# A change to a kernel

A Trainium2 kernel in Tile for eight cores. Each change is traced through the code before it is run; then its result is given, and at the end why.

## The inputs

From the reference program:

~~~python
kernel_name = 'mk_prb_d1_jaxref_r8_fab4a4'
_drawn_inputs = setup_float32
def setup_float32(seed: int=0):
    np.random.seed(seed)
    _w = jnp.asarray
    def _L0_attn_setup():
        import jax, jax.numpy as jnp
        import numpy as np
        EPS = 1e-08
        GROUPS = 128
        def log_g(x):
            return jnp.where(x >= 0, jnp.log(jax.nn.relu(x) + 0.5 + EPS), -jax.nn.softplus(-x) + EPS)
        def grouped_linear(x, W):
            B, S, D = x.shape
            G = W.shape[0]
            xg = x.reshape(B, S, G, D // G)
            y = jnp.einsum('bsgi,goi->bsgo', xg, W)
            return y.reshape(B, S, -1)
        def parallel_scan_log(log_coeffs, log_values):
            a_star = jnp.cumsum(log_coeffs + EPS, axis=1)
            log_h0_plus_b_star = jax.lax.cumlogsumexp(log_values - a_star, axis=1)
            return jnp.exp(a_star + log_h0_plus_b_star)
        key = jax.random.key(0)
        k_x, k_f, k_i, k_h = jax.random.split(key, 4)
        B, S, D, H = (4, 1024, 128, 128)
        din_g, dout_g = (D // GROUPS, H // GROUPS)
        fan_in = din_g
        bound = 1.0 / np.sqrt(fan_in)
        x_t = jax.random.normal(k_x, (B, S, D), dtype=jnp.float32)
        Wf = jax.random.uniform(k_f, (GROUPS, dout_g, din_g), jnp.float32, -bound, bound)
        Wi = jax.random.uniform(k_i, (GROUPS, dout_g, din_g), jnp.float32, -bound, bound)
        Wh = jax.random.uniform(k_h, (GROUPS, dout_g, din_g), jnp.float32, -bound, bound)
        return {'x_t': x_t, 'Wf': Wf, 'Wi': Wi, 'Wh': Wh}
    _L0_attn_in = _L0_attn_setup()
    def _L0_ffn_setup():
        import jax, jax.numpy as jnp
        import numpy as np
        TOP_K = 2
        key = jax.random.key(0)
        ks = jax.random.split(key, 5)
        B, T, D, F, E = (4, 256, 128, 512, 8)
        s = 0.02
        return {'x': jax.random.normal(ks[0], (B, T, D), jnp.float32), 'gate_w': jax.random.normal(ks[1], (D, E), jnp.float32) * s, 'w1': jax.random.normal(ks[2], (E, D, F), jnp.float32) * s, 'w3': jax.random.normal(ks[3], (E, D, F), jnp.float32) * s, 'w2': jax.random.normal(ks[4], (E, F, D), jnp.float32) * s}
    _L0_ffn_in = _L0_ffn_setup()
    _d = {'L0_attn_x_t': _L0_attn_in['x_t'], 'L0_attn_Wf': _L0_attn_in['Wf'], 'L0_attn_Wi': _L0_attn_in['Wi'], 'L0_attn_Wh': _L0_attn_in['Wh'], 'L0_ffn_gate_w': _L0_ffn_in['gate_w'], 'L0_ffn_w1': _L0_ffn_in['w1'], 'L0_ffn_w3': _L0_ffn_in['w3'], 'L0_ffn_w2': _L0_ffn_in['w2']}
    _x0 = _d['L0_attn_x_t']
    _d['L0_attn_x_t'] = jax.random.normal(jax.random.fold_in(jax.random.key(0), 1), (8, 256, 128), dtype=_x0.dtype)
    del _x0
    return _d
def setup_float32(seed=0):
    import zlib
    import numpy as np
    out = dict(_drawn_inputs(seed))
    spreads = {}
    factors = {'L0_ffn_gate_w': 8.0,
     'L0_ffn_w1': 8.0,
     'L0_ffn_w3': 8.0,
     'L0_ffn_w2': 8.0,
     'L0_attn_Wf': 6.197,
     'L0_attn_Wi': 5.353}
    for name, (base, spread) in spreads.items():
        noise = np.random.default_rng([zlib.crc32(name.encode()), seed]).standard_normal(out[name].shape)
        drawn = base * np.exp(spread * noise) if base else spread * noise
        out[name] = jnp.asarray(drawn.astype(out[name].dtype))
    for name, factor in factors.items():
        out[name] = (out[name] * factor).astype(out[name].dtype)
    return out
def setup_inputs():
    return {k: jnp.asarray(v).astype(jnp.bfloat16) for k, v in setup_float32(0).items()}
~~~

## The kernel

This version passes the check below.

~~~python
import concourse.bass as bass
import concourse.tile as tile
from concourse import mybir
from concourse import replica_groups as rg
from concourse.libnrt import PhysicalAddress
FP32 = mybir.dt.float32
BF16 = mybir.dt.bfloat16
ALU = mybir.AluOpType
ACTF = mybir.ActivationFunctionType
AX = mybir.AxisListType
ET = mybir.EngineType
B, S, D, E, F = 8, 256, 128, 8, 512
LN_EPS = 1e-5
EPS = 1e-8
C = 96
def input_shard_spec():
    return {"L0_attn_x_t": (("core_a", "core_b", "hbm"), None, None)}
def kernel(tc, ins, outs):
    nc = tc.nc
    with (
        tc.tile_pool(name="const", bufs=1) as cp,
        tc.tile_pool(name="work", bufs=1) as wp,
        tc.tile_pool(name="rot", bufs=4) as rp,
        tc.tile_pool(name="ps_m", bufs=2, space=bass.MemoryType.PSUM) as ps_m,
        tc.tile_pool(name="ps_1", bufs=2, space=bass.MemoryType.PSUM) as ps_1,
        tc.tile_pool(name="ps_3", bufs=2, space=bass.MemoryType.PSUM) as ps_3,
        tc.tile_pool(name="ps_y", bufs=1, space=bass.MemoryType.PSUM) as ps_y,
        tc.tile_pool(name="ps_o", bufs=1, space=bass.MemoryType.PSUM) as ps_o,
    ):
        body(tc, nc, ins, outs[0], cp, wp, rp, ps_m, ps_1, ps_3, ps_y, ps_o)
def body(tc, nc, ins, out, cp, wp, rp, ps_m, ps_1, ps_3, ps_y, ps_o):
    x = ins["L0_attn_x_t"]
    V, A, G, T = nc.vector, nc.scalar, nc.gpsimd, nc.tensor
    ordered = tc.manual_schedule(engines={ET.PE, ET.Activation, ET.DVE, ET.Pool, ET.SP})
    ordered.__enter__()
    x_sb = cp.tile([128, 2, D], BF16, name="x_sb")
    nc.sync.dma_start(out=x_sb[:], in_=x[0].rearrange("(p j) d -> p j d", j=2))
    g_sb = cp.tile([128, E], BF16, name="g_sb")
    A.dma_start(out=g_sb[:], in_=ins["L0_ffn_gate_w"][:, :])
    A.preload_act_table_set("natural_log_exp_and_others")
    wb = cp.tile([128, 2], BF16, name="wb")
    wa = cp.tile([128, 4], FP32, name="wa")
    wn = cp.tile([128, 1], FP32, name="wn")
    A.dma_start(out=wb[:, 0:1], in_=ins["L0_attn_Wf"].rearrange("g o i -> g (o i)"))
    nc.sync.dma_start(out=wb[:, 1:2], in_=ins["L0_attn_Wi"].rearrange("g o i -> g (o i)"))
    G.dma_start(out=wa[:, 2:3], in_=ins["L0_attn_Wh"].rearrange("g o i -> g (o i)"))
    w1 = cp.tile([128, E, F], BF16, name="w1")
    w3 = cp.tile([128, E, F], BF16, name="w3")
    w2 = cp.tile([128, E, 4, D], BF16, name="w2")
    for e0 in range(0, E, 2):
        sl = slice(e0, e0 + 2)
        nc.sync.dma_start(out=w1[:, sl, :], in_=ins["L0_ffn_w1"][sl].rearrange("e d f -> d e f"))
        nc.sync.dma_start(out=w3[:, sl, :], in_=ins["L0_ffn_w3"][sl].rearrange("e d f -> d e f"))
        nc.sync.dma_start(
            out=w2[:, sl, :, :], in_=ins["L0_ffn_w2"][sl].rearrange("e (p c) d -> p e c d", c=4)
        )
    warm = cp.tile([128, 512], BF16, name="warm")
    V.memset(warm[:], 0.0)
    ones = cp.tile([128, 128], BF16, name="ones")
    V.memset(ones[:], 1.0)
    eps_c = cp.tile([128, 1], FP32, name="eps_c")
    V.memset(eps_c[:], LN_EPS)
    rep = cp.tile([128, 2, 8], FP32, name="rep")
    V.memset(rep[:], 3.0e38)
    every = cp.tile([128, 8, S], BF16, name="every")
    V.memset(every[:], 0.0)
    ident = cp.tile([128, 128], BF16, name="ident")
    G.memset(ident[:], 0.0)
    G.affine_select(
        out=ident[:], in_=ident[:], compare_op=ALU.not_equal, fill=1.0,
        base=0, pattern=[[-1, 128]], channel_multiplier=1,
    )
    upper = cp.tile([128, 128], BF16, name="upper")
    G.affine_select(
        out=upper[:], in_=ones[:], compare_op=ALU.is_ge, fill=0.0,
        base=0, pattern=[[1, 128]], channel_multiplier=-1,
    )
    slot_i = cp.tile([128, C], mybir.dt.int32, name="slot_i")
    G.iota(slot_i[:], pattern=[[1, C]], base=1, channel_multiplier=0)
    slot = cp.tile([128, C], BF16, name="slot")
    G.tensor_copy(out=slot[:], in_=slot_i[:])
    cc_cm = tc.collective(
        replica_groups=[list(range(8))], shared_outs=[every[:]], sems=1
    )
    cc = cc_cm.__enter__()
    def warmup(k, w=512):
        wps = ps_1.tile([128, 512], FP32, name="wps", tag="h1")
        for _ in range(k):
            T.matmul(wps[:, :w], lhsT=warm[:, :128], rhs=warm[:, :w], start=True, stop=True)
    warmup(4)
    st = wp.tile([128, 2, 6], FP32, name="st")
    mv = wp.tile([128, 2, 2], FP32, name="mv")
    for j in range(2):
        V.bn_stats(out=st[:, j, :], in_=x_sb[:, j, :])
    for j in range(2):
        V.bn_aggr(out=mv[:, j, :], in_=st[:, j, :])
    xT_ps = ps_m.tile([128, 2, 128], BF16, name="xT_ps", tag="m")
    for j in range(2):
        T.transpose(xT_ps[:, j, :], x_sb[:, j, :], ident[:])
    lg_ps = ps_m.tile([128, 3, E], FP32, name="lg_ps", tag="m")
    T.matmul(lg_ps[:, 2, :], lhsT=ones[:], rhs=g_sb[:], start=True, stop=True)
    o_ps = ps_o.tile([128, 2, D], FP32, name="o_ps")
    T.matmul(o_ps[:], lhsT=ident[:], rhs=x_sb[:], start=True, stop=False, skip_group_check=True)
    warmup(1)
    warmup(1, 192)
    xT = wp.tile([128, 2, 128], BF16, name="xT")
    A.copy(out=xT[:], in_=xT_ps[:])
    gc = wp.tile([128, E], FP32, name="gc")
    V.scalar_tensor_tensor(
        out=gc[:], in0=lg_ps[:, 2, :], scalar=-1.0 / D, in1=g_sb[:], op0=ALU.mult, op1=ALU.add
    )
    rstd = wp.tile([128, 2], FP32, name="rstd")
    lnv = wp.tile([128, 2], FP32, name="lnv")
    A.activation(out=lnv[:], in_=mv[:, :, 1], func=ACTF.Ln, bias=eps_c[:])
    A.activation(out=rstd[:], in_=lnv[:], func=ACTF.Exp, scale=-0.5)
    G.tensor_copy(out=wa[:, 0:2], in_=wb[:])
    G.tensor_scalar(out=wn[:], in0=wa[:, 2:3], scalar1=-1.0, scalar2=None, op0=ALU.mult)
    G.tensor_scalar(out=wa[:, 3:4], in0=wa[:, 2:3], scalar1=0.5, scalar2=None, op0=ALU.mult)
    gh = wp.tile([128, E], BF16, name="gh")
    V.tensor_copy(out=gh[:], in_=gc[:])
    gl = wp.tile([128, E], BF16, name="gl")
    V.tensor_tensor(out=gl[:], in0=gc[:], in1=gh[:], op=ALU.subtract)
    for j in range(2):
        T.matmul(lg_ps[:, j, :], lhsT=xT[:, j, :], rhs=gh[:], start=True, stop=False)
        T.matmul(lg_ps[:, j, :], lhsT=xT[:, j, :], rhs=gl[:], start=False, stop=True)
    warmup(1, 320)
    xn = wp.tile([128, 2, D], BF16, name="xn")
    xnT_ps = ps_m.tile([128, 2, 128], BF16, name="xnT_ps", tag="m")
    for j in range(2):
        V.tensor_scalar(
            out=xn[:, j, :], in0=x_sb[:, j, :], scalar1=mv[:, j, 0:1],
            scalar2=rstd[:, j : j + 1], op0=ALU.subtract, op1=ALU.mult,
        )
        T.transpose(xnT_ps[:, j, :], xn[:, j, :], ident[:])
    warmup(4)
    z = lg_ps[:, 0:2, :]
    t8 = wp.tile([128, 2, 8], FP32, name="t8")
    for j in range(2):
        V.max(out=t8[:, j, :], in_=z[:, j, :])
    V.tensor_copy(out=rep[:, :, 0:2], in_=t8[:, :, 0:2])
    ar = wp.tile([128, 2, E], FP32, name="ar")
    V.tensor_tensor(
        out=ar[:], in0=z, in1=t8[:, :, 0:1].to_broadcast([128, 2, E]), op=ALU.subtract
    )
    xnT = wp.tile([128, 2, 128], BF16, name="xnT")
    V.tensor_copy(out=xnT[:], in_=xnT_ps[:])
    xa = xnT[:].rearrange("d j p -> d (j p)")
    V.tensor_tensor(
        out=ar[:], in0=ar[:], in1=rstd[:].unsqueeze(2).to_broadcast([128, 2, E]), op=ALU.mult
    )
    ex = wp.tile([128, 2, E], FP32, name="ex")
    A.activation(out=ex[:], in_=ar[:], func=ACTF.Exp)
    ab = wp.tile([128, 2, S], FP32, name="ab")
    for k in range(2):
        V.tensor_scalar(
            out=ab[:, k, :], in0=xa, scalar1=wa[:, k : k + 1], scalar2=-40.0,
            op0=ALU.mult, op1=ALU.max,
        )
        A.activation(out=ab[:, k, :], in_=ab[:, k, :], func=ACTF.Exp, scale=-1.0)
    uu = wp.tile([128, 2, S], FP32, name="uu")
    for k in range(2):
        G.tensor_scalar(
            out=uu[:, k, :], in0=xa, scalar1=wa[:, k : k + 1], scalar2=-40.0,
            op0=ALU.mult, op1=ALU.min,
        )
    G.tensor_tensor(out=uu[:, 0, :], in0=uu[:, 0, :], in1=uu[:, 1, :], op=ALU.subtract)
    zr = wp.tile([128, 2, E], FP32, name="zr")
    for j in range(2):
        V.match_replace(
            out=zr[:, j, :], in_to_replace=rep[:, j, :], in_values=z[:, j, :], imm_value=3.0e38
        )
    A.activation(out=ab[:], in_=ab[:], func=ACTF.Ln, bias=1.0)
    A.preload_act_table_set("silu_and_others")
    pairs = lambda ap: ap.rearrange("p j (g k) -> p g j k", k=2)
    mk = wp.tile([128, 4, 2, 2], BF16, name="mk")
    V.tensor_tensor(out=mk[:], in0=pairs(zr[:]), in1=pairs(z), op=ALU.is_gt)
    pos_ps = ps_m.tile([128, 24], FP32, name="pos_ps", tag="m")
    pv = pos_ps[:, 0:16].rearrange("p (g j k) -> p g j k", g=4, j=2)
    nv = pos_ps[:, 16:24].rearrange("p (g k) -> p g k", g=4)
    T.matmul(pv[:, :, 0, :], lhsT=upper[:], rhs=mk[:, :, 0, :], start=True, stop=True)
    T.matmul(pv[:, :, 1, :], lhsT=upper[:], rhs=mk[:, :, 1, :], start=True, stop=False)
    T.matmul(pv[:, :, 1, :], lhsT=ones[:], rhs=mk[:, :, 0, :], start=False, stop=True)
    for j in range(2):
        T.matmul(nv, lhsT=ones[:], rhs=mk[:, :, j, :], start=j == 0, stop=j == 1)
    warmup(2)
    posm = wp.tile([128, 16, 2], BF16, name="posm")
    V.tensor_tensor(
        out=posm[:], in0=pos_ps[:, 0:16].unsqueeze(2).to_broadcast([128, 16, 2]),
        in1=mk[:].rearrange("p g j k -> p (g j k)").unsqueeze(2).to_broadcast([128, 16, 2]),
        op=ALU.mult,
    )
    P = wp.tile([128, 4, 2, 2, C], BF16, name="P")
    Pw = wp.tile([128, 4, 2, 2, C], BF16, name="Pw")
    wi = wp.tile([128, 16, 2], BF16, name="wi")
    slots = slot[:].rearrange("p (s d) -> p s d", d=2).unsqueeze(1).to_broadcast([128, 4, C // 2, 2])
    def per_slot(t, g):
        return t[:, g].rearrange("p j k (s d) -> p (j k) s d", d=2)
    def per_token(t, g):
        return t[:, 4 * g : 4 * g + 4, :].unsqueeze(2).to_broadcast([128, 4, C // 2, 2])
    def choose(g):
        V.tensor_tensor(out=per_slot(P, g), in0=slots, in1=per_token(posm, g), op=ALU.is_equal)
    def weigh(g, eng):
        eng.tensor_tensor(
            out=per_slot(Pw, g), in0=per_slot(P, g), in1=per_token(wi, g), op=ALU.mult
        )
    xg = wp.tile([128, E, C], BF16, name="xg")
    PT = wp.tile([128, E, 2, 128], BF16, name="PT")
    xg_pss, PT_pss = {}, {}
    def gather(g, pool, tag):
        xg_ps = xg_pss[g] = pool.tile([128, 2, C], FP32, name="xg_ps", tag=tag)
        for j in range(2):
            T.matmul(xg_ps[:], lhsT=xn[:, j, :], rhs=P[:, g, j], start=j == 0, stop=j == 1)
    def gather_out(g, eng, k0=0, k1=2):
        (eng.copy if eng is A else eng.tensor_copy)(
            out=xg[:, 2 * g + k0 : 2 * g + k1, :], in_=xg_pss[g][:, k0:k1, :]
        )
    def flip(g):
        PT_ps = PT_pss[g] = ps_m.tile([128, 2, 2, 128], BF16, name="PT_ps", tag="m")
        for k in range(2):
            for j in range(2):
                T.transpose(PT_ps[:C, k, j, :], Pw[:, g, j, k, :], ident[:])
    def flip_out(g, eng):
        (eng.copy if eng is A else eng.tensor_copy)(
            out=PT[:C, 2 * g : 2 * g + 2], in_=PT_pss[g][:C]
        )
    h1s, h3s, s1s, hhs = {}, {}, {}, {}
    y_all = ps_y.tile([128, 4, D], FP32, name="y_all")
    def mm1(e):
        h1 = h1s[e] = ps_1.tile([128, 4, C], FP32, name="h1", tag="h1")
        for c in range(4):
            T.matmul(h1[:, c, :], lhsT=w1[:, e, c::4], rhs=xg[:, e, :], start=True, stop=True)
    def mm3(e):
        h3 = h3s[e] = ps_3.tile([128, 4, C], FP32, name="h3", tag="h3")
        for c in range(4):
            T.matmul(h3[:, c, :], lhsT=w3[:, e, c::4], rhs=xg[:, e, :], start=True, stop=True)
    def silu(e):
        s1 = s1s[e] = rp.tile([128, 4, C], BF16, name="s1", tag="s1")
        A.activation(out=s1[:], in_=h1s[e][:], func=ACTF.Silu)
    def mult(e):
        hh = hhs[e] = rp.tile([128, 4, C], BF16, name="hh", tag="hh")
        V.tensor_tensor(out=hh[:], in0=s1s[e][:], in1=h3s[e][:], op=ALU.mult)
    def mm2(e):
        for c in range(4):
            T.matmul(
                y_all[:C, e % 4, :], lhsT=hhs[e][:, c, :], rhs=w2[:, e, c, :],
                start=c == 0, stop=c == 3, skip_group_check=True,
            )
    y_sb = wp.tile([128, E, D], BF16, name="y_sb")
    def y_out(e):
        A.copy(out=y_sb[:C, e, :], in_=y_all[:C, e % 4, :])
    def scatter(e):
        for j in range(2):
            T.matmul(
                o_ps[:, j, :], lhsT=PT[:C, e, j, :], rhs=y_sb[:C, e, :], start=False,
                stop=False, skip_group_check=True,
            )
    cnt = wp.tile([128, 1], FP32, name="cnt")
    cnt_i = wp.tile([128, 1], mybir.dt.int32, name="cnt_i")
    exm = wp.tile([128, 4, 2, 2], FP32, name="exm")
    den = wp.tile([128, 2], FP32, name="den")
    rden = wp.tile([128, 2], FP32, name="rden")
    V.reduce_max(out=cnt[:], in_=nv, axis=AX.XY)
    choose(0)
    gather(0, ps_3, "h3")
    V.tensor_copy(out=cnt_i[:], in_=cnt[:])
    choose(1)
    gather(1, ps_3, "h3")
    gather_out(0, V, 0, 1)
    V.tensor_tensor(out=exm[:], in0=pairs(ex[:]), in1=mk[:], op=ALU.mult)
    gather_out(0, V, 1, 2)
    V.reduce_sum(out=den[:], in_=exm[:].rearrange("p g j k -> p j g k"), axis=AX.XY)
    gather_out(1, V)
    V.reciprocal(out=rden[:], in_=den[:])
    for j in range(2):
        V.tensor_scalar(
            out=wi[:].rearrange("p (g j k) d -> p g j k d", g=4, j=2)[:, :, j],
            in0=exm[:, :, j, :].unsqueeze(3).to_broadcast([128, 4, 2, 2]),
            scalar1=rden[:, j : j + 1], scalar2=None, op0=ALU.mult,
        )
    n_max = nc.values_load(cnt_i[0:1, 0:1])
    with tc.If(n_max > C):
        posq = wp.tile([128, 2, E], FP32, name="posq")
        wiq = wp.tile([128, 2, E], FP32, name="wiq")
        p1 = wp.tile([128, 2, 2, C], BF16, name="p1")
        un = lambda t: t[:, :, 0].rearrange("p (g j k) -> p g j k", g=4, j=2)
        G.tensor_copy(out=pairs(posq[:]), in_=un(posm))
        G.tensor_copy(out=pairs(wiq[:]), in_=un(wi))
        with tc.For_i(1, -(-S // C)) as _:
            G.tensor_scalar(out=posq[:], in0=posq[:], scalar1=-float(C), scalar2=None, op0=ALU.add)
            with tc.For_i(0, E) as e:
                ee = bass.ds(e, 1)
                for j in range(2):
                    G.tensor_scalar(
                        out=p1[:, 0, j, :], in0=slot[:], scalar1=posq[:, j, ee], scalar2=None,
                        op0=ALU.is_equal,
                    )
                    G.tensor_scalar(
                        out=p1[:, 1, j, :], in0=p1[:, 0, j, :], scalar1=wiq[:, j, ee],
                        scalar2=None, op0=ALU.mult,
                    )
                q_ps = y_all[:, 1, :C]
                for j in range(2):
                    T.matmul(
                        q_ps, lhsT=xn[:, j, :], rhs=p1[:, 0, j, :], start=j == 0, stop=j == 1
                    )
                xq = rp.tile([128, C], BF16, name="xq", tag="xq")
                A.copy(out=xq[:], in_=q_ps)
                q1 = ps_1.tile([128, 4, C], FP32, name="q1", tag="h1")
                q3 = ps_3.tile([128, 4, C], FP32, name="q3", tag="h3")
                for w, q in ((w1, q1), (w3, q3)):
                    for c in range(4):
                        T.matmul(
                            q[:, c, :], lhsT=w[:, ee, c::4].rearrange("d o f -> d (o f)"),
                            rhs=xq[:], start=True, stop=True,
                        )
                sq = rp.tile([128, 4, C], FP32, name="sq", tag="sq")
                A.activation(out=sq[:], in_=q1[:], func=ACTF.Silu)
                vq = rp.tile([128, 4, C], FP32, name="vq", tag="vq")
                A.copy(out=vq[:], in_=q3[:])
                hq = rp.tile([128, 4, C], BF16, name="hq", tag="hq")
                G.tensor_tensor(out=hq[:], in0=sq[:], in1=vq[:], op=ALU.mult)
                for c in range(4):
                    T.matmul(
                        y_all[:C, 0, :], lhsT=hq[:, c, :],
                        rhs=w2[:, ee, c, :].rearrange("p o d -> p (o d)"),
                        start=c == 0, stop=c == 3, skip_group_check=True,
                    )
                yq = rp.tile([128, D], BF16, name="yq", tag="y")
                A.copy(out=yq[:C], in_=y_all[:C, 0, :])
                t_ps = ps_m.tile([128, 2, 128], BF16, name="t_ps", tag="m")
                for j in range(2):
                    T.transpose(t_ps[:C, j, :], p1[:, 1, j, :], ident[:])
                tq = rp.tile([128, 2, 128], BF16, name="tq", tag="tq")
                A.copy(out=tq[:C], in_=t_ps[:C])
                for j in range(2):
                    T.matmul(
                        o_ps[:, j, :], lhsT=tq[:C, j, :], rhs=yq[:C], start=False,
                        stop=False, skip_group_check=True,
                    )
    th = wp.tile([128, 2, S], FP32, name="th")
    tt = wp.tile([128, 2, S], FP32, name="tt")
    hm = wp.tile([128, S], FP32, name="hm")
    t1 = wp.tile([128, S], FP32, name="t1")
    fs = wp.tile([128, 128, 2], FP32, name="fs")
    vs = wp.tile([128, 128, 2], FP32, name="vs")
    hs = wp.tile([128, S], BF16, name="hs")
    e1 = 1.0 + EPS
    jp = lambda ap: ap.rearrange("d (j p) -> d p j", j=2)
    def attention(step):
        if step == 1:
            G.tensor_tensor(out=tt[:, 0, :], in0=ab[:, 0, :], in1=ab[:, 1, :], op=ALU.subtract)
            G.tensor_tensor(out=tt[:, 0, :], in0=tt[:, 0, :], in1=uu[:, 0, :], op=ALU.subtract)
        if step == 2:
            A.activation(out=tt[:, 1, :], in_=xa, func=ACTF.Relu, scale=wn[:])
            A.activation(out=hm[:], in_=xa, func=ACTF.Relu, scale=wa[:, 3:4])
        if step == 3:
            A.activation(out=th[:, 0, :], in_=tt[:, 0, :], func=ACTF.Tanh, scale=0.5)
            A.activation(out=th[:, 1, :], in_=tt[:, 1, :], func=ACTF.Tanh, scale=-0.5)
        if step == 4:
            V.tensor_scalar(out=t1[:], in0=th[:, 0, :], scalar1=1.0, scalar2=None, op0=ALU.add)
            V.scalar_tensor_tensor(
                out=hm[:], in0=th[:, 1, :], scalar=0.25, in1=hm[:], op0=ALU.mult, op1=ALU.add
            )
            V.tensor_scalar(
                out=fs[:], in0=jp(th[:, 0, :]), scalar1=-0.5 * e1, scalar2=0.5 * e1,
                op0=ALU.mult, op1=ALU.add,
            )
        if step == 5:
            V.scalar_tensor_tensor(
                out=vs[:], in0=jp(hm[:]), scalar=0.25 * (1.0 + 2 * EPS), in1=jp(t1[:]),
                op0=ALU.add, op1=ALU.mult,
            )
        if step == 6:
            V.tensor_tensor_scan(
                out=hs[:], data0=fs[:].rearrange("d p j -> d (p j)"),
                data1=vs[:].rearrange("d p j -> d (p j)"), initial=0.0,
                op0=ALU.mult, op1=ALU.add,
            )
        if step == 7:
            for j in range(2):
                T.matmul(
                    o_ps[:, j, :], lhsT=hs[:, j::2], rhs=ident[:], start=False, stop=False,
                    skip_group_check=True,
                )
    mm1(0)
    mm3(0)
    silu(0)
    weigh(0, V)
    mm1(1)
    mm3(1)
    silu(1)
    attention(1)
    for e in range(E):
        if e > 0:
            y_out(e - 1)
        mult(e)
        if e < 2:
            choose(2 + e)
        if e in (1, 2, 3):
            weigh(e, G)
        if e + 2 < E:
            mm1(e + 2)
            silu(e + 2)
        if e == 0:
            gather(2, ps_m, "m")
            gather_out(2, A)
            attention(2)
        if e == 1:
            flip(0)
            flip_out(0, V)
        if e == 2:
            attention(3)
            flip(1)
            flip_out(1, A)
            scatter(0)
        if e == 3:
            scatter(1)
            flip(2)
            flip_out(2, V)
        if e == 4:
            flip(3)
            flip_out(3, A)
        if e > 3:
            scatter(e - 2)
        mm2(e)
        if e + 2 < E:
            mm3(e + 2)
        if e == 1:
            gather(3, ps_m, "m")
            gather_out(3, A)
        if e == 3:
            attention(4)
        if e == 4:
            attention(5)
        if e == 5:
            attention(6)
            attention(7)
    y_out(E - 1)
    scatter(E - 2)
    scatter(E - 1)
    ordered.__exit__(None, None, None)
    fin = wp.tile([128, 2, D], BF16, name="fin")
    V.tensor_copy(out=fin[:], in_=o_ps[:])
    nc.sync.dma_start(out=out[0].rearrange("(p j) d -> p j d", j=2), in_=fin[:])
    fin2 = fin[:].rearrange("p j d -> p (j d)")
    for arm in tc.SwitchCoreId([ET.Pool], n=128):
        r = arm.logical % 8
        base = arm.logical - r
        here = arm.pa.phys
        dst = rg.logical_to_physical_core_id(base, arm.node_id_4)
        if r != 0:
            pa = PhysicalAddress.from_phys(dst)
            cc.remote_dma(
                every[:, r, :], fin2, remote_sem=cc.sems[0], pid=pa.pnc,
                routing_id=pa.rid, dma_engine_mask=rg.get_dma_mask_from_physical(here, dst),
            )
        else:
            cc.wait_entry_barrier(synchronizes=[])
            total = sum(
                bin(rg.get_dma_mask_from_physical(
                    rg.logical_to_physical_core_id(base + q, arm.node_id_4), here)).count("1")
                for q in range(1, 8)
            )
            cc.wait_inc(cc.sems[0], total, acquire=[every[:]])
    cc_cm.__exit__(None, None, None)
    nc.sync.dma_start(
        out=out[1:8].rearrange("r (p j) d -> p r (j d)", j=2), in_=every[:, 1:8, :]
    )
~~~

## The check

Each version is built for the chip and then run in the instruction-level simulator with its race detector on. The run must end, and the outputs must be finite and agree with the reference within bounds. A version can fail by a data race, a semaphore race, a deadlock, NaN or inf, wrong values, a read of memory that it has not written, or a refusal by the build. The simulator fills memory that was never written with NaN and refuses most reads of bytes that still belong to an earlier tile. Tile gives a tile its slot at its first write; tiles of one tag take their slots in the order in which the code first writes them, while other ready work may be reordered; a deadlock over slots is found when the kernel is built.

## Change 1, to the kernel above

~~~diff
--- before.py
+++ after.py
@@ -183,6 +183,11 @@
     for j in range(2):
         T.matmul(nv, lhsT=ones[:], rhs=mk[:, :, j, :], start=j == 0, stop=j == 1)
     warmup(2)
+    exm = wp.tile([128, 4, 2, 2], FP32, name="exm")
+    den = wp.tile([128, 2], FP32, name="den")
+    rden = wp.tile([128, 2], FP32, name="rden")
+    V.tensor_tensor(out=exm[:], in0=pairs(ex[:]), in1=mk[:], op=ALU.mult)
+    V.reduce_sum(out=den[:], in_=exm[:].rearrange("p g j k -> p j g k"), axis=AX.XY)
     posm = wp.tile([128, 16, 2], BF16, name="posm")
     V.tensor_tensor(
         out=posm[:], in0=pos_ps[:, 0:16].unsqueeze(2).to_broadcast([128, 16, 2]),
@@ -254,29 +259,23 @@
                 o_ps[:, j, :], lhsT=PT[:C, e, j, :], rhs=y_sb[:C, e, :], start=False,
                 stop=False, skip_group_check=True,
             )
-    cnt = wp.tile([128, 1], FP32, name="cnt")
     cnt_i = wp.tile([128, 1], mybir.dt.int32, name="cnt_i")
-    exm = wp.tile([128, 4, 2, 2], FP32, name="exm")
-    den = wp.tile([128, 2], FP32, name="den")
-    rden = wp.tile([128, 2], FP32, name="rden")
-    V.reduce_max(out=cnt[:], in_=nv, axis=AX.XY)
+    V.reduce_max(out=cnt_i[:], in_=nv, axis=AX.XY)
     choose(0)
     gather(0, ps_3, "h3")
-    V.tensor_copy(out=cnt_i[:], in_=cnt[:])
+    V.reciprocal(out=rden[:], in_=den[:])
     choose(1)
     gather(1, ps_3, "h3")
     gather_out(0, V, 0, 1)
-    V.tensor_tensor(out=exm[:], in0=pairs(ex[:]), in1=mk[:], op=ALU.mult)
-    gather_out(0, V, 1, 2)
-    V.reduce_sum(out=den[:], in_=exm[:].rearrange("p g j k -> p j g k"), axis=AX.XY)
-    gather_out(1, V)
-    V.reciprocal(out=rden[:], in_=den[:])
     for j in range(2):
         V.tensor_scalar(
             out=wi[:].rearrange("p (g j k) d -> p g j k d", g=4, j=2)[:, :, j],
             in0=exm[:, :, j, :].unsqueeze(3).to_broadcast([128, 4, 2, 2]),
             scalar1=rden[:, j : j + 1], scalar2=None, op0=ALU.mult,
         )
+    gather_out(0, V, 1, 2)
+    gather_out(1, V)
+    choose(2)
     n_max = nc.values_load(cnt_i[0:1, 0:1])
     with tc.If(n_max > C):
         posq = wp.tile([128, 2, E], FP32, name="posq")
@@ -350,8 +349,9 @@
         if step == 1:
             G.tensor_tensor(out=tt[:, 0, :], in0=ab[:, 0, :], in1=ab[:, 1, :], op=ALU.subtract)
             G.tensor_tensor(out=tt[:, 0, :], in0=tt[:, 0, :], in1=uu[:, 0, :], op=ALU.subtract)
+        if step == 0:
+            A.activation(out=tt[:, 1, :], in_=xa, func=ACTF.Relu, scale=wn[:])
         if step == 2:
-            A.activation(out=tt[:, 1, :], in_=xa, func=ACTF.Relu, scale=wn[:])
             A.activation(out=hm[:], in_=xa, func=ACTF.Relu, scale=wa[:, 3:4])
         if step == 3:
             A.activation(out=th[:, 0, :], in_=tt[:, 0, :], func=ACTF.Tanh, scale=0.5)
@@ -385,56 +385,55 @@
     mm1(0)
     mm3(0)
     silu(0)
-    weigh(0, V)
     mm1(1)
     mm3(1)
     silu(1)
+    attention(0)
+    gather(2, ps_m, "m")
+    weigh(0, G)
     attention(1)
+    for g in (1, 2, 3):
+        weigh(g, G)
     for e in range(E):
         if e > 0:
             y_out(e - 1)
         mult(e)
-        if e < 2:
-            choose(2 + e)
-        if e in (1, 2, 3):
-            weigh(e, G)
+        if e == 0:
+            choose(3)
+        if e == 2:
+            attention(2)
+        if e == 3:
+            attention(3)
         if e + 2 < E:
             mm1(e + 2)
             silu(e + 2)
         if e == 0:
-            gather(2, ps_m, "m")
             gather_out(2, A)
-            attention(2)
         if e == 1:
             flip(0)
-            flip_out(0, V)
-        if e == 2:
-            attention(3)
-            flip(1)
-            flip_out(1, A)
-            scatter(0)
-        if e == 3:
-            scatter(1)
-            flip(2)
-            flip_out(2, V)
-        if e == 4:
-            flip(3)
-            flip_out(3, A)
-        if e > 3:
+            gather(3, ps_m, "m")
+        if e in (3, 4, 5):
+            flip(e - 2)
+        if e > 1:
             scatter(e - 2)
+        if e == 7:
+            attention(7)
         mm2(e)
         if e + 2 < E:
             mm3(e + 2)
         if e == 1:
-            gather(3, ps_m, "m")
             gather_out(3, A)
+            flip_out(0, V)
         if e == 3:
+            flip_out(1, A)
+        if e == 4:
+            flip_out(2, V)
             attention(4)
-        if e == 4:
+        if e == 5:
             attention(5)
-        if e == 5:
+            flip_out(3, A)
+        if e == 6:
             attention(6)
-            attention(7)
     y_out(E - 1)
     scatter(E - 2)
     scatter(E - 1)
~~~

### Trace

1. Hunks in order.
 - Hunk 1: `exm`, `den`, `rden` are created earlier; the product and `reduce_sum` move ahead of `posm` on Vector.
 - Hunk 2: `cnt` goes and `reduce_max` writes int32 `cnt_i` from `nv` (PSUM tag "m"); `reciprocal` and the `wi` writes move ahead of `gather_out(0, V, 1, 2)` and `gather_out(1, V)`; `choose(2)` is placed before `values_load`.
 - Hunk 3: the Relu into `tt[:, 1, :]` becomes attention step 0.
 - Hunk 4: `gather(2, ps_m, "m")` and all four `weigh` calls move ahead of the expert loop, all on GpSimd; `choose(3)` stays in the loop at e = 0; flips, flip_outs, scatters and attention steps are rescheduled over `o_ps`, `PT`, tag "m".

2. Hunk 1. Is each input written by then? `ex` is written by `A.activation(out=ex[:], in_=ar[:], func=ACTF.Exp)` and `mk` by the `is_gt` line, both printed above the new lines. All operands are SBUF. `den` is written before `V.reciprocal(out=rden[:], in_=den[:])`. No second declaration remains lower down, since the diff removes the old ones. This closes.

3. Hunk 2, the count. `V.reduce_max(out=cnt_i[:], in_=nv, axis=AX.XY)` reads fp32 PSUM, which Vector may read, and writes int32 SBUF at [128, 1]. Values are whole counts of at most 256. The Trainium skill puts the exact range of Vector's fp32 arithmetic below 2^24, so the conversion loses nothing. A maximum is no accumulated sum. `cnt` has no other reader in the printed code. The `nc.values_load(cnt_i[0:1, 0:1])` that follows reads the name just written.

4. Hunk 2, the weights. `wi` needs `exm` and `rden`; both precede it on Vector in program order, and Tile supplies the same-engine wait. The `wi` write fills both d positions through a broadcast of [128, 4, 2, 2], unchanged. The If body reads `un(wi)` and `un(posm)`, both written earlier.

5. Hunk 2, tag "h3" (2 slots). gather(0) takes one, gather(1) the other. Both are freed by Vector: `gather_out(0, V, 0, 1)`, then `gather_out(0, V, 1, 2)`, then `gather_out(1, V)`. Could `mm3(0)` on PE wait on something behind it? Vector needs `rden` and `choose(1)` first, and none of these need mm3. It closes by this dependency order.

6. Hunk 3. `tt[:, 1, :]` reads `xa` and `wn`, with `wn` from `G.tensor_scalar(out=wn[:], ...)` near the top. Step 1 writes `tt[:, 0, :]`, a disjoint half. Step 3 at e = 3 reads both halves after steps 0 and 1; `hm` is written at e = 2 and read at e = 4. Step 5 falls at e = 5, step 6 at e = 6, step 7 at e = 7 before `mm2(7)`. Each producer precedes its reader.

7. Hunk 4, tag "m" (2 slots). `pos_ps` is last read by `posm` and `reduce_max`, both early on Vector. Then gather(2) takes a slot and flip(0) at e = 1 the other. gather(3) at e = 1 needs gather(2)'s slot, which Scalar frees with `gather_out(2, A)` at e = 0. That copy sits behind `silu(2)`, whose `mm1(2)` is issued earlier on PE. flip(1) at e = 3 and flip(2) at e = 4 take slots freed by `gather_out(3, A)` and `flip_out(0, V)` at e = 1. flip(3) at e = 5 follows `flip_out(1, A)` at e = 3. No cycle forms.

8. Hunk 4, scatters. At e = 2 scatter(0) needs PT[0], from `flip_out(0, V)` at e = 1. At e = 4 scatter(2) needs flip_out(1) at e = 3. At e = 6 scatter(4) needs flip_out(2) at e = 4. After the loop scatter(6) and scatter(7) need flip_out(3) at e = 5. `y_out(e - 2)` is issued one trip earlier in each case inside the loop. These hold.

9. Hunk 4, `xg`. mm1(4) at e = 2 reads `xg[:, 4, :]`, written by `gather_out(2, A)` at e = 0. mm1(6) at e = 4 reads what `gather_out(3, A)` wrote at e = 1. gather(2) itself reads `P[:, 2]`, which the new `choose(2)` above `values_load` has written. gather(3) at e = 1 follows `choose(3)` at e = 0.

10. Hunk 4, the weigh calls. `weigh(g, eng)` reads `per_slot(P, g)` and writes `per_slot(Pw, g)`. Who has written each P[:, g] by then?
 - g = 0: `choose(0)`; g = 1: `choose(1)`; g = 2: `choose(2)`, all printed earlier.
 - g = 3: the only writer is `if e == 0: choose(3)`, inside `for e in range(E)`. The loop `for g in (1, 2, 3): weigh(g, G)` stands above it.
 So `weigh(3, G)` is issued before any line writes `P[:, 3]`.

11. Could dependency tracking still put the choice first? Tile derives dependencies from the order in which the code writes accesses. The read in `weigh(3, G)` comes first and the write in `choose(3)` second, so the edge is write-after-read: it makes `choose(3)` wait for the read. The order is held the wrong way round. It is therefore not a race either.

12. Does anything else fill those bytes? `P` is one tile of `wp` with bufs=1, shape [128, 4, 2, 2, 96], and no memset covers it. The old code had `weigh(3)` at e = 3, after `choose(3)` at e = 1; no second `weigh(3)` remains. On every run the multiply takes the bytes of `P[:, 3]`, 2 × 2 × 96 bf16 per partition, as never written, so NaN in the simulator. NaN times `wi` would stay NaN in `Pw[:, 3]`, pass flip(3) into PT[6] and PT[7], and reach `o_ps` through scatter(6) and scatter(7).

13. Ranking. Steps 2 to 9 leave no other fault. The one found is certain on every schedule: the read of the unwritten `P[:, 3]` by `weigh(3, G)`, ahead of any output. The NaN it would carry to the output is the consequence, so a NaN report is the next likeliest form. Forecast: failure by a read of memory never written.

Verdict before the run: it reads memory that it has not written, or goes out of bounds (chance of passing: 3 in 100).

### Result

The version read memory that it had not written, or went out of bounds.

~~~text
concourse.bass_interp.WorkerFailure: Worker process crashed during simulation: 1 (exit code 1), 2 (exit code 1), 3 (exit code 1), 4 (exit code 1), 5 (exit code 1), 6 (exit code 1), 7 (exit code 1), 8 (exit code 1)
Worker 1 raised RuntimeError: Attempt to read data for sbuf tensor P_267 (id: 44) accessed memory that's uninitialized
(The other workers' errors are in this exception's `raised`, and on stderr.)
~~~

## Trying a fix

Step 10 found this fault: the sbuf tensor P_267 is tile `P`, and `weigh(3, G)` reads `P[:, 3]` before `choose(3)`. The repair must put that read after that write. Moving only the multiply keeps Vector's order and GpSimd's order unchanged; the other groups are already chosen.

~~~diff
--- before.py
+++ after.py
@@ -393,5 +393,5 @@
     weigh(0, G)
     attention(1)
-    for g in (1, 2, 3):
+    for g in (1, 2):
         weigh(g, G)
     for e in range(E):
@@ -401,4 +401,5 @@
         if e == 0:
             choose(3)
+            weigh(3, G)
         if e == 2:
             attention(2)
~~~

The multiply now follows `choose(3)`, so Tile makes GpSimd wait for Vector's write, and `flip(3)` at e = 5 still follows it. `choose(3)` sits behind `mult(0)`, whose inputs need nothing from `weigh(3, G)`, so no cycle arises. No tile or space is added. The remaining risk is a hidden fault in the int32 maximum or the rescheduled tag "m"; the slot order and the producers, recounted, hold, so a pass is likely. Chance of passing: 91 in 100.

The patched version passed the check.

The run confirms that the multiply for group 3 after its choice passes the check; the patched version was not run on a chip. The patch cures the fault, since the read now follows the write. It gives up only issuing `weigh(3, G)` ahead of the loop. Placing `choose(3)` above the `weigh` loop would mend it too, but puts it ahead of `mult(0)` on Vector. No run tested the other hunks alone.

## Why change 1 failed

The rule is the one of step 11: where Tile tracks two accesses and orders them by a dependency, it runs in the order in which the code writes the two accesses, so outside the body of a run-time loop (`tc.For_i`) a write so placed after a read can only wait for that read and can never feed it. Before the change, `choose(3)` at e = 1 stood ahead of `weigh(3, G)` at e = 3, which protected these lines.

A chip would be harmed too (not run): the code multiplies leftover bytes by `wi`, and scatter(6) and scatter(7) carry the products into `o_ps`, so the last two experts would likely get wrong weights.

The trace in hindsight. The forecast was right, and by the real cause. Steps 10 to 12 decided it and hold: the writer of each `P[:, g]` was sought before its `weigh`, tracking could not reverse the order, and nothing else fills the 2 × 2 × 96 = 384 elements per partition. Step 1 is inexact: `weigh(0, V)` already stood above the expert loop and only moved lower and to GpSimd, and `choose(3)` came to e = 0 from e = 1. All eight workers crashed, and the one error printed, that of worker 1, is the read, so it was reported before any check of the output for NaN. The failing run left the int32 `cnt_i` and the scatter order open; the patched version keeps them and passes in the simulator.

To carry over. When calls of a helper are hoisted out of a loop as a group, check for every index that the producer of that slice stands ahead of the new place; here three of four choices were ahead of their `weigh` and one was not.
